# A change to a kernel

A Trainium2 kernel in Tile for eight cores. Each change is traced through the code before it is run; then its result is given, and at the end why.

## The inputs

From the reference program:

~~~python
kernel_name = 'mk_conv_attn_hybrid_d2_conv_nhwc384_r4_77bb5d'
~~~

The reference program's inputs, by name, type and shape, before any split over the cores:

~~~text
x: bfloat16 [8, 32, 32, 96]
L0_conv_Wg: bfloat16 [96, 8]
L0_conv_bg: bfloat16 [8]
L0_conv_W1: bfloat16 [8, 96, 384]
L0_conv_b1: bfloat16 [8, 384]
L0_conv_W2: bfloat16 [8, 384, 96]
L0_conv_b2: bfloat16 [8, 96]
L1_attn_w_attn: bfloat16 [288, 96]
L1_attn_b_attn: bfloat16 [288]
L1_attn_w_proj: bfloat16 [96, 96]
L1_attn_b_proj: bfloat16 [96]
L1_ffn_gate_w: bfloat16 [96, 4]
L1_ffn_gate_b: bfloat16 [4]
L1_ffn_w1: bfloat16 [4, 96, 384]
L1_ffn_b1: bfloat16 [4, 384]
L1_ffn_w2: bfloat16 [4, 384, 96]
L1_ffn_b2: bfloat16 [4, 96]
~~~

## The kernel

This version passes the check below.

~~~python
from contextlib import nullcontext
from concourse import bass, mybir
from concourse.masks import make_identity
from concourse.libnrt import PhysicalAddress, get_dma_mask_from_physical, logical_to_physical_core_id
BF = mybir.dt.bfloat16
F32 = mybir.dt.float32
ACTF = mybir.ActivationFunctionType
ALU = mybir.AluOpType
AX = mybir.AxisListType.X
ENG = mybir.EngineType
def input_shard_spec():
    return {"x": (("core_a", "core_b", "hbm"), None, None, None)}
def kernel(tc, ins, outs):
    nc = tc.nc
    out = outs[0]
    P = 128
    D = 96
    HID = 384
    C = 8
    NE0 = 8
    NE1 = 4
    H = 6
    ins = {k: v[tuple(slice(None) for _ in v.shape)] for k, v in ins.items()}
    out = out[tuple(slice(None) for _ in out.shape)]
    with (
        tc.tile_pool(name="w", bufs=1) as wp,
        tc.tile_pool(name="work", bufs=2) as work,
        tc.tile_pool(name="hbuf", bufs=6) as hp,
        tc.tile_pool(name="pbig", bufs=2, space=bass.MemoryType.PSUM) as pbig,
        tc.tile_pool(name="py", bufs=3, space=bass.MemoryType.PSUM) as py,
        tc.tile_pool(name="psm", bufs=1, space=bass.MemoryType.PSUM) as psm,
        tc.manual_schedule(engines={ENG.Activation, ENG.DVE}),
    ):
        def sm(shape, dt=F32, name="sm"):
            return psm.tile(shape, dt, tag="sm", name=name)
        def yb(shape, dt=F32, name="yb"):
            return py.tile(shape, dt, tag="yb", name=name)
        def mm(o, lhsT, rhs, start=True, stop=True, **kw):
            return nc.tensor.matmul(o, lhsT, rhs, start=start, stop=stop, **kw)
        def blockmask(nblk, per, name):
            t = wp.tile([nblk * per, nblk, D], BF, name=name)
            nc.gpsimd.memset(t[:].rearrange("p a b -> p (a b)").bitcast(F32), 1.0019378662109375)
            nc.gpsimd.affine_select(
                out=t[:], in_=t[:], compare_op=ALU.is_ge, fill=0.0, base=0,
                pattern=[[-per, nblk], [0, D]], channel_multiplier=1,
            )
            nc.gpsimd.affine_select(
                out=t[:], in_=t[:], compare_op=ALU.is_ge, fill=0.0, base=per - 1,
                pattern=[[per, nblk], [0, D]], channel_multiplier=-1,
            )
            return t
        def ones_rows(t, eng):
            eng.memset(t[D : t.shape[0], :].bitcast(F32), 1.0019378662109375)
        x_tok = wp.tile([P, C, D], BF, name="x_tok")
        xf = ins["x"].rearrange("b h w d -> (b h w) d")
        nc.sync.dma_start(out=x_tok[:, 0:4, :], in_=xf[0:512].rearrange("(p c) d -> p c d", c=4))
        nc.scalar.dma_start(
            out=x_tok[:, 4:8, :].rearrange("p (a c) d -> p a c d", a=2),
            in_=xf[512:1024].rearrange("(a p c) d -> p a c d", a=2, c=2),
        )
        w1 = wp.tile([P, NE0, HID], BF, name="w1")
        w1v = ins["L0_conv_W1"].rearrange("e d f -> d e f")
        ones = wp.tile([P, 1], BF, name="ones")
        nc.vector.memset(ones[:], 1.0)
        tbl = wp.tile([P, 1], BF, name="tbl")
        mhalf = wp.tile([P, 8], F32, name="mhalf")
        nc.vector.memset(mhalf[:], -0.5)
        g3 = wp.tile([D, 32, 3], F32, name="g3")
        nc.vector.memset(g3[:], 1.0 / 3072.0)
        nc.vector.memset(w1[D:P].rearrange("p e f -> p (e f)").bitcast(F32), 0.0)
        nc.scalar.dma_start(out=w1[D : D + 1, :, :], in_=ins["L0_conv_b1"].unsqueeze(0))
        wg0 = wp.tile([D + 1, NE0], BF, name="wg0")
        nc.scalar.dma_start(out=wg0[0:D, :], in_=ins["L0_conv_Wg"][:, :])
        nc.sync.dma_start(out=w1[0:D, 0:2, :], in_=w1v[:, 0:2, :])
        nc.scalar.dma_start(out=wg0[D : D + 1, :], in_=ins["L0_conv_bg"].unsqueeze(0))
        nc.scalar.activation(tbl[:], ones[:], ACTF.Gelu)
        w2 = wp.tile([P, NE0, 3, D], BF, name="w2")
        w2v = ins["L0_conv_W2"].rearrange("e (p g) o -> p e g o", g=3)
        nc.scalar.dma_start(out=w2[:, 0:4], in_=w2v[:, 0:4])
        nc.sync.dma_start(out=w1[0:D, 2:8, :], in_=w1v[:, 2:8, :])
        nc.sync.dma_start(out=w2[:, 4:8], in_=w2v[:, 4:8])
        wat = wp.tile([D, 4, D], BF, name="wat")
        nc.sync.dma_start(out=wat[:, 0:3, :], in_=ins["L1_attn_w_attn"].rearrange("(s r) d -> r s d", s=3))
        nc.sync.dma_start(out=wat[:, 3, :], in_=ins["L1_attn_w_proj"][:, :])
        b2r = wp.tile([C * NE0, D], BF, name="b2r")
        nc.sync.dma_start(
            out=b2r[:], in_=ins["L0_conv_b2"].unsqueeze(0).to_broadcast([C, NE0, D])
        )
        waT = wp.tile([D + 1, 4, D], BF, name="waT")
        nc.sync.dma_start(out=waT[D : D + 1, 0:3, :], in_=ins["L1_attn_b_attn"].rearrange("(o s r) -> o s r", o=1, s=3))
        nc.sync.dma_start(out=waT[D : D + 1, 3, :], in_=ins["L1_attn_b_proj"].unsqueeze(0))
        wg1 = wp.tile([D + 1, NE1], BF, name="wg1")
        nc.sync.dma_start(out=wg1[0:D, :], in_=ins["L1_ffn_gate_w"][:, :])
        nc.sync.dma_start(out=wg1[D : D + 1, :], in_=ins["L1_ffn_gate_b"].unsqueeze(0))
        xnT = wp.tile([P, C * P], BF, name="xnT")
        ones_rows(xnT, nc.vector)
        x2T = wp.tile([P, C * P], BF, name="x2T")
        f1 = wp.tile([P, NE1, HID], BF, name="f1")
        nc.vector.memset(f1[D:P].rearrange("p e f -> p (e f)").bitcast(F32), 0.0)
        nc.sync.dma_start(out=f1[0:D, :, :], in_=ins["L1_ffn_w1"].rearrange("e d f -> d e f"))
        nc.sync.dma_start(out=f1[D : D + 1, :, :], in_=ins["L1_ffn_b1"].unsqueeze(0))
        f2 = wp.tile([P, NE1, 3, D], BF, name="f2")
        nc.sync.dma_start(out=f2[:], in_=ins["L1_ffn_w2"].rearrange("e (p g) o -> p e g o", g=3))
        fb2r = wp.tile([4 * NE1, D], BF, name="fb2r")
        nc.sync.dma_start(
            out=fb2r[:], in_=ins["L1_ffn_b2"].unsqueeze(0).to_broadcast([4, NE1, D])
        )
        ones_rows(x2T, nc.vector)
        ident = wp.tile([P, P], BF, name="ident")
        make_identity(nc, ident[:])
        nc.gpsimd.affine_select(
            out=g3[:], in_=g3[:], compare_op=ALU.is_ge, fill=0.0, base=0,
            pattern=[[-3, 32], [0, 3]], channel_multiplier=1,
        )
        nc.gpsimd.affine_select(
            out=g3[:], in_=g3[:], compare_op=ALU.is_ge, fill=0.0, base=2,
            pattern=[[3, 32], [0, 3]], channel_multiplier=-1,
        )
        b2blk = blockmask(C, NE0, "b2blk")
        fb2blk = blockmask(4, NE1, "fb2blk")
        warm = yb([P, 512], F32, "warm")
        for _ in range(5):
            mm(warm[:], ones[:].to_broadcast([P, P]), ones[:].to_broadcast([P, 512]))
        gram = sm([D, D + 1], F32, "gram")
        for i in range(8):
            xc = x_tok[:, i, :]
            mm(gram[:, 0:D], xc, xc, start=(i == 0), stop=(i == 7), skip_group_check=True)
            mm(gram[:, D : D + 1], xc, ones[:], start=False, stop=(i == 7), skip_group_check=True)
        xT_ps = yb([D, C * P], BF, "xT_ps")
        for i in range(8):
            nc.tensor.transpose(xT_ps[:, i * P : (i + 1) * P], x_tok[:, i, :], ident[:])
        junk = work.tile([D, D], F32, name="junk")
        st = work.tile([D, 3], F32, name="st")
        nc.vector.scalar_tensor_tensor(
            out=junk[:], in0=gram[:, 0:D], scalar=1.0, in1=ident[0:D, 0:D],
            op0=ALU.mult, op1=ALU.mult, accum_out=st[:, 1:2],
        )
        nc.vector.tensor_copy(out=st[:, 0:1], in_=gram[:, D : D + 1])
        nc.vector.tensor_scalar(out=st[:, 2:3], in0=gram[:, D : D + 1], scalar1=-1.0, scalar2=None, op0=ALU.mult)
        ones2 = wp.tile([P, 1], BF, name="ones2")
        nc.vector.tensor_copy(out=ones2[0:D], in_=st[:, 0:1])
        nc.vector.memset(ones2[:], 1.0)
        gst_ps = sm([D, 3], F32, "gst_ps")
        mm(gst_ps[:], g3[:].rearrange("p a b -> p (a b)"), st[:])
        for _ in range(4):
            mm(warm[:], ones2[:].to_broadcast([P, P]), ones2[:].to_broadcast([P, 512]))
        gst = work.tile([D, 3], F32, name="gst")
        nc.vector.tensor_copy(out=gst[:], in_=gst_ps[:])
        gvar = work.tile([D, 2], F32, name="gvar")
        nc.vector.scalar_tensor_tensor(
            out=gvar[:, 0:1], in0=gst[:, 0:1], scalar=gst[:, 2:3], in1=gst[:, 1:2],
            op0=ALU.mult, op1=ALU.add,
        )
        nc.vector.tensor_scalar(
            out=gvar[:, 0:1], in0=gvar[:, 0:1], scalar1=0.0, scalar2=1e-5, op0=ALU.max, op1=ALU.add
        )
        nc.gpsimd.tensor_tensor(out=gvar[:, 1:2], in0=gvar[:, 0:1], in1=mhalf[:D, 0:1], op=ALU.pow)
        for hf in range(2):
            hs = slice(hf * 512, hf * 512 + 512)
            nc.vector.tensor_scalar(
                out=xnT[0:D, hs], in0=xT_ps[:, hs], scalar1=gst[:, 2:3], scalar2=gvar[:, 1:2],
                op0=ALU.add, op1=ALU.mult,
            )
        nc.vector.tensor_tensor(
            out=b2blk[:], in0=b2blk[:], in1=b2r[:].unsqueeze(1).to_broadcast([C * NE0, C, D]), op=ALU.mult
        )
        xlT = wp.tile([D + 1, C * P], BF, name="xlT")
        yT = wp.tile([D + 1, C * P], BF, name="yT")
        va = wp.tile([P, C, H, 17], BF, name="va")
        wqk = wp.tile([D + 1, 2, P], BF, name="wqk")
        cbias = wp.tile([P, P], BF, name="cbias")
        kz = wp.tile([P, H, C * P], BF, name="kz")
        hmask = wp.tile([P, H], F32, name="hmask")
        nc.gpsimd.memset(hmask[:], 1.0)
        nc.gpsimd.affine_select(
            out=hmask[:], in_=hmask[:], compare_op=ALU.is_ge, fill=0.0, base=0, pattern=[[-17, H]], channel_multiplier=1,
        )
        nc.gpsimd.affine_select(
            out=hmask[:], in_=hmask[:], compare_op=ALU.is_ge, fill=0.0, base=16, pattern=[[17, H]], channel_multiplier=-1,
        )
        ones_rows(xlT, nc.gpsimd)
        nc.gpsimd.memset(va[:, :, :, 16:17], 1.0)
        nc.gpsimd.memset(wqk[:], 0.0)
        nc.gpsimd.memset(wqk[D : D + 1, 1, 0 : 17 * H].rearrange("p (h d) -> p h d", d=17)[:, :, 0:1], 1.0)
        nc.gpsimd.memset(cbias[:], 0.0)
        nc.gpsimd.affine_select(
            out=cbias[:], in_=cbias[:], compare_op=ALU.is_ge, fill=-1.0e30, base=0,
            pattern=[[1, P]], channel_multiplier=-1,
        )
        nc.gpsimd.memset(kz[:, 0:3].rearrange("p h t -> p (h t)").bitcast(F32), 0.0)
        nc.gpsimd.memset(kz[:, 3:6].rearrange("p h t -> p (h t)").bitcast(F32), 0.0)
        ones_rows(yT, nc.gpsimd)
        lgpad = {}
        for c0, n in ((0, 4), (4, 2), (6, 2)):
            lgpad[c0] = wp.tile([P, n, 8], F32, name="lgpad%d" % c0)
            nc.gpsimd.memset(lgpad[c0][:], -3.0e38)
        acc = wp.tile([P, C, D], F32, name="acc")
        o_sb = wp.tile([P, C, D], BF, name="o_sb")
        gates = {"f": wp.tile([P, C, NE1], F32, name="gf")}
        def top2(lg, nch, E, name):
            m1 = work.tile([P, nch], F32, name=name + "m1")
            nc.vector.tensor_reduce(out=m1[:], in_=lg[:], axis=AX, op=ALU.max)
            l2 = work.tile([P, nch, E], F32, name=name + "l2")
            nc.vector.tensor_tensor(
                out=l2[:], in0=lg[:], in1=m1[:].unsqueeze(2).to_broadcast([P, nch, E]), op=ALU.is_ge
            )
            nc.vector.scalar_tensor_tensor(
                out=l2[:], in0=l2[:], scalar=-3.0e38, in1=lg[:], op0=ALU.mult, op1=ALU.add
            )
            m2 = work.tile([P, nch], F32, name=name + "m2")
            nc.vector.tensor_reduce(out=m2[:], in_=l2[:], axis=AX, op=ALU.max)
            mask = work.tile([P, nch, E], F32, name=name + "mask")
            nc.vector.tensor_tensor(
                out=mask[:], in0=lg[:], in1=m2[:].unsqueeze(2).to_broadcast([P, nch, E]), op=ALU.is_ge
            )
            return m1, m2, mask
        def conv_gates():
            lp = sm([P, C, NE0], F32, "lp")
            for c in range(C):
                mm(lp[:, c, :], xnT[0 : D + 1, c * P : (c + 1) * P], wg0[:])
            lg = work.tile([P, C, NE0], F32, name="clg")
            nc.vector.tensor_copy(out=lg[:], in_=lp[:])
            m1, m2, mask = top2(lg, C, NE0, "c")
            s = work.tile([P, C], F32, name="cs")
            nc.vector.tensor_tensor(out=s[:], in0=m1[:], in1=m2[:], op=ALU.add)
            d = work.tile([P, C, NE0], F32, name="cd")
            nc.vector.scalar_tensor_tensor(
                out=d[:], in0=s[:].unsqueeze(2).to_broadcast([P, C, NE0]), scalar=-0.5, in1=lg[:],
                op0=ALU.mult, op1=ALU.add,
            )
            yield
            t = work.tile([P, C, NE0], F32, name="ct")
            nc.scalar.activation(t[:], d[:], ACTF.Tanh)
            nc.vector.tensor_scalar(out=t[:], in0=t[:], scalar1=0.5, scalar2=0.5, op0=ALU.mult, op1=ALU.add)
            g = work.tile([P, C, NE0], F32, name="cg")
            nc.vector.tensor_tensor(out=g[:], in0=t[:], in1=mask[:], op=ALU.mult)
            gates["c"] = g
        def conv_bias():
            g = gates["c"]
            gb = work.tile([P, C * NE0], BF, name="cgb")
            nc.vector.tensor_copy(out=gb[:], in_=g[:].rearrange("p c e -> p (c e)"))
            gp = sm([C * NE0, P], BF, "gp")
            nc.tensor.transpose(gp[:], gb[:], ident[:])
            gT = work.tile([C * NE0, P], BF, name="cgT")
            nc.vector.tensor_copy(out=gT[:], in_=gp[:])
            gates["bc"] = bc = wp.tile([P, C, D], F32, name="bc")
            for hf in range(2):
                hs = slice(hf * 4, hf * 4 + 4)
                ap = sm([P, 4, D], F32, "ap")
                mm(ap[:], gT[:], b2blk[:, hs, :])
                yield 1
                nc.vector.tensor_tensor(out=bc[:, hs], in0=ap[:], in1=x_tok[:, hs], op=ALU.add)
        def wprep():
            wtp = sm([D, 4, D], BF, "wtp")
            for s in range(4):
                nc.tensor.transpose(wtp[:, s, :], wat[:, s, :], ident[:D, :D])
            nc.vector.tensor_tensor(
                out=fb2blk[:], in0=fb2blk[:], in1=fb2r[:].unsqueeze(1).to_broadcast([4 * NE1, 4, D]), op=ALU.mult
            )
            nc.vector.tensor_copy(out=waT[0:D], in_=wtp[:])
            wv = waT[:, 0:2, :].rearrange("p s (h d) -> p s h d", d=16)
            wo = wqk[:, :, 0 : 17 * H].rearrange("p s (h d) -> p s h d", d=17)
            nc.vector.tensor_scalar(
                out=wo[:, 0, :, 1:17], in0=wv[:, 0], scalar1=0.25, scalar2=None, op0=ALU.mult
            )
            nc.vector.tensor_copy(out=wo[:, 1, :, 1:17], in_=wv[:, 1])
            yield 1
        SAFE = (72.0 / (97.0 * 0.25)) ** 4
        def guard():
            hd16 = wp.tile([D, H, 16], BF, name="hd16")
            nc.gpsimd.memset(hd16[:], 1.0)
            nc.gpsimd.affine_select(
                out=hd16[:], in_=hd16[:], compare_op=ALU.is_ge, fill=0.0, base=0,
                pattern=[[-16, H], [0, 16]], channel_multiplier=1,
            )
            nc.gpsimd.affine_select(
                out=hd16[:], in_=hd16[:], compare_op=ALU.is_ge, fill=0.0, base=15,
                pattern=[[16, H], [0, 16]], channel_multiplier=-1,
            )
            hsum = wp.tile([D, H], F32, name="hsum")
            nc.gpsimd.tensor_copy(out=hsum[:], in_=hd16[:, :, 0])
            yield 2
            gq = sm([D, 2, D], F32, "gq")
            for i in range(2):
                mm(gq[:, i, :], waT[:, i, :], waT[:, i, :], start=i == 0, skip_group_check=True)
            gm = work.tile([D, 2, D], BF, name="gm")
            nc.vector.tensor_tensor(
                out=gm[:], in0=gq[:],
                in1=hd16[:].rearrange("p h d -> p (h d)").unsqueeze(1).to_broadcast([D, 2, D]), op=ALU.mult,
            )
            yield 1
            gp = sm([D, 2, D], F32, "gqk")
            for i in range(2):
                mm(gp[:, i, :], gm[:, i, :], gm[:, 1 - i, :], start=i == 0, skip_group_check=True)
            ga = work.tile([D, D], F32, name="ga")
            nc.vector.tensor_copy(out=ga[:], in_=gp[:, 0, :])
            gj = work.tile([D, D], F32, name="gj")
            gr = work.tile([D, 1], F32, name="gr")
            nc.vector.scalar_tensor_tensor(
                out=gj[:], in0=gp[:, 1, :], scalar=1.0, in1=ga[:], op0=ALU.mult, op1=ALU.mult, accum_out=gr[:],
            )
            yield 1
            gh = sm([1, H], F32, "gh")
            mm(gh[:], gr[:], hsum[:])
            ok = work.tile([1, H], F32, name="ok")
            nc.vector.tensor_scalar(out=ok[:], in0=gh[:], scalar1=SAFE, scalar2=None, op0=ALU.is_le)
            yield 1
            bad = work.tile([1, 1], F32, name="bad")
            nc.vector.tensor_reduce(out=bad[:], in_=ok[:], axis=AX, op=ALU.add)
            flag = wp.tile([1, 1], mybir.dt.int32, name="flag")
            nc.vector.tensor_scalar(
                out=flag[:], in0=bad[:], scalar1=-1.0, scalar2=float(H), op0=ALU.mult, op1=ALU.add
            )
            gates["flag"] = nc.values_load(flag[0:1, 0:1], engines=(ENG.PE, ENG.DVE), min_val=0, max_val=H)
        def shift(c0, n):
            hs = slice(c0 * P, (c0 + n) * P)
            rows = 17 * H
            with tc.If(gates["flag"] > 0):
                mx = work.tile([P, n, H, 2], F32, tag="mx", bufs=1, name="mx")
                nc.vector.memset(mx[:], -3.0e38)
                for h in range(H):
                    qz = work.tile([rows, n * P], BF, tag="qz", bufs=2, name="qz")
                    nc.vector.tensor_scalar(
                        out=qz[:], in0=qf[0:rows, hs], scalar1=hmask[0:rows, h : h + 1], scalar2=None, op0=ALU.mult
                    )
                    for c in range(n):
                        q = c0 + c
                        for i, j0 in enumerate(range(0, q + 1, 4)):
                            js = min(4, q + 1 - j0)
                            rp = sm([P, 4 * P], F32, "rp")
                            mm(rp[:, 0 : js * P], qz[:, c * P : (c + 1) * P], kf[:, j0 * P : (j0 + js) * P],
                               stop=j0 + js <= q, skip_group_check=True)
                            if j0 + js > q:
                                mm(rp[:, (js - 1) * P : js * P], cbias[:], ident[:], start=False, skip_group_check=True)
                            nc.vector.tensor_reduce(
                                out=mx[:, c, h, i : i + 1], in_=rp[:, 0 : js * P], axis=AX, op=ALU.max
                            )
                mn = work.tile([P, n, P], BF, tag="mn", bufs=1, name="mn")
                nc.vector.memset(mn[:], 0.0)
                mv = mn[:, :, 0:rows].rearrange("p c (h d) -> p c h d", d=17)[:, :, :, 0]
                nc.vector.tensor_tensor(out=mv, in0=mx[:, :, :, 0], in1=mx[:, :, :, 1], op=ALU.max)
                nc.vector.tensor_scalar(out=mv, in0=mv, scalar1=-1.0, scalar2=None, op0=ALU.mult)
                sp = sm([P, n * P], F32, "sp")
                mm(sp[:], ident[:], qf[:, hs], stop=False, skip_group_check=True)
                for c in range(n):
                    mm(sp[:, c * P : (c + 1) * P], mn[:, c, :], ident[:], start=False, skip_group_check=True)
                nc.vector.tensor_copy(out=qf[:, hs], in_=sp[:])
        def layernorm(s0, n, dst, name, gaps):
            stt = work.tile([P, n, 6], F32, name=name + "st")
            mvv = work.tile([P, n, 2], F32, name=name + "mv")
            for c in range(n):
                nc.vector.bn_stats(out=stt[:, c, :], in_=acc[:, s0 + c, :])
                if c == 1 and n > 2:
                    yield 1
            for c in range(n):
                nc.vector.bn_aggr(out=mvv[:, c, :], in_=stt[:, c, :])
            ve = work.tile([P, n], F32, name=name + "ve")
            nc.vector.tensor_scalar(out=ve[:], in0=mvv[:, :, 1], scalar1=1e-5, scalar2=None, op0=ALU.add)
            rs = work.tile([P, n], F32, name=name + "rs")
            nc.gpsimd.tensor_tensor(out=rs[:], in0=ve[:], in1=mhalf[:, 0:n], op=ALU.pow)
            yield gaps[0]
            xn = work.tile([P, n, D], BF, name=name + "xn")
            for c in range(n):
                nc.vector.tensor_scalar(
                    out=xn[:, c, :], in0=acc[:, s0 + c, :], scalar1=mvv[:, c, 0:1], scalar2=rs[:, c : c + 1],
                    op0=ALU.subtract, op1=ALU.mult,
                )
                if c == 1 and n > 2:
                    yield 1
            yield gaps[1]
            tp = sm([D, n, P], BF, name + "tp")
            with urgent(s0 if name == "l2" else 0):
                for c in range(n):
                    nc.tensor.transpose(tp[:, c, :], xn[:, c, :], ident[:])
            nc.vector.tensor_copy(out=dst, in_=tp[:])
            yield gaps[2]
        qf = wp.tile([P, C * P], BF, name="qf")
        kf = wp.tile([17 * H, C * P], BF, name="kf")
        def qkv(c0, n, gaps, nk=0, g=2):
            hs = slice(c0 * P, (c0 + n) * P)
            if gaps is not None:
                yield from layernorm(c0, n, xlT[0:D, hs].rearrange("d (p c) -> d c p", c=n), "l1", gaps)
            kp = sm([P, n * P], F32, "kp")
            mm(kp[:], wqk[:, 1, :], xlT[:, hs])
            nc.vector.tensor_copy(out=kf[:, hs], in_=kp[0 : 17 * H, :])
            for h in range(nk):
                nc.vector.tensor_scalar(
                    out=kz[0 : 17 * H, h, hs], in0=kf[:, hs], scalar1=hmask[0 : 17 * H, h : h + 1], scalar2=None,
                    op0=ALU.mult,
                )
            for h in range(nk, H):
                rs = slice(17 * h, 17 * h + 17)
                nc.sync.dma_start(out=kz[rs, h, hs], in_=kf[rs, hs])
            yield g
            qp = sm([P, n * P], F32, "qp")
            mm(qp[:], wqk[:, 0, :], xlT[:, hs])
            nc.vector.tensor_copy(out=qf[:, hs], in_=qp[:])
            yield g
            shift(c0, n)
            yield g
            vp = sm([P, n, D], F32, "vp")
            for c in range(n):
                cc = c0 + c
                mm(vp[:, c, :], xlT[:, cc * P : (cc + 1) * P], waT[:, 2, :])
            nc.vector.tensor_copy(
                out=va[:, c0 : c0 + n, :, 0:16],
                in_=vp[:].rearrange("p c (h d) -> p c h d", h=H),
            )
            yield 1
        def moe_units(s0, n, E, xT, w1t, w2t, gkey, last):
            ts = slice(s0 * P, (s0 + n) * P)
            w = n * P
            per = 1024 // w
            cur = {}
            def make(t):
                items = [divmod(per * t + i, 3) for i in range(per)]
                def produce():
                    hps = pbig.tile([P, 1024], F32, tag="big", name="hps")
                    for i, (e, f) in enumerate(items):
                        wv = w1t[:, e, :].rearrange("p (q g) -> p g q", g=3)
                        mm(hps[:, i * w : i * w + w], wv[:, f, :], xT[:, ts])
                    h = hp.tile([P, 1024], BF, tag="h", name="h")
                    nc.scalar.activation(h[:], hps[:], ACTF.Gelu)
                    cur[t] = h
                def consume():
                    h = cur.pop(t)
                    g = gates[gkey]
                    for i, (e, f) in enumerate(items):
                        if f == 0:
                            cur["y"] = yb([P, n, D], F32, "y")
                        y = cur["y"]
                        for c in range(n):
                            mm(y[:, c, :], h[:, i * w + c * P : i * w + (c + 1) * P], w2t[:, e, f, :],
                               start=(f == 0 and c == 0), stop=(f == 2), skip_group_check=True)
                        if f < 2:
                            continue
                        an = acc[:, s0 : s0 + n]
                        if last and s0 == 6 and e < E - 1:
                            ys = work.tile([P, n, D], BF, tag="ys", bufs=3, name="ys")
                            for c in range(n):
                                nc.scalar.activation(
                                    ys[:, c, :], y[:, c, :], ACTF.Copy, scale=g[:, s0 + c, e : e + 1]
                                )
                            cur.setdefault("ys", []).append(ys)
                            continue
                        if "ys" in cur:
                            bsum = gates["bsum"]
                            for ys in cur["ys"]:
                                mm(bsum[:], ident[:], ys[:], start=False, stop=ys is cur["ys"][-1], skip_group_check=True)
                            nc.vector.tensor_tensor(out=an, in0=an, in1=bsum[:], op=ALU.add)
                        if e < E - (2 if not last else 4 if s0 else 1):
                            split = e == E - (2 if last else 3)
                            if split:
                                tmp = work.tile([P, n, D], F32, tag="part", bufs=2, name="part")
                                cur["part"] = tmp
                            else:
                                tmp = work.tile([P, n, D], F32, tag="tmp", bufs=6, name="tmp")
                            nc.vector.tensor_tensor(
                                out=tmp[:], in0=y[:],
                                in1=g[:, s0 : s0 + n, e : e + 1].to_broadcast([P, n, D]), op=ALU.mult,
                            )
                            hook()
                            if split:
                                continue
                            if not last and e == 0:
                                cur["src"] = gates["bc"][:, s0 : s0 + n] if s0 else tmp[:]
                                if not s0:
                                    continue
                            nc.gpsimd.tensor_tensor(out=an, in0=tmp[:], in1=cur.pop("src", an), op=ALU.add)
                            if not last and not s0 and e == 4:
                                nc.gpsimd.tensor_tensor(out=an, in0=an, in1=gates["bc"][:, 0:n], op=ALU.add)
                            continue
                        dst = (o_sb if last and e == E - 1 else acc)[:, s0 : s0 + n]
                        src = an
                        if not last or not s0:
                            src = cur["part"][:]
                            if last or e == E - 2:
                                dst = src
                        for c in range(n):
                            nc.vector.scalar_tensor_tensor(
                                out=dst[:, c, :], in0=y[:, c, :], scalar=g[:, s0 + c, e : e + 1],
                                in1=src[:, c, :], op0=ALU.mult, op1=ALU.add,
                            )
                            hook()
                        if last and not s0:
                            for c in range(0, n, 2):
                                nc.vector.tensor_tensor(
                                    out=o_sb[:, c : c + 2], in0=src[:, c : c + 2, :], in1=an[:, c : c + 2, :], op=ALU.add
                                )
                                hook()
                        if not last and e == E - 2:
                            nc.vector.tensor_tensor(out=src, in0=src, in1=an, op=ALU.add)
                return produce, consume
            return [make(t) for t in range(E * 3 // per)]
        def urgent(c0):
            return tc.high_priority() if c0 == 6 else nullcontext()
        o_tiles = {}
        last_p = [None]
        def att_units(c0, n, order):
            cur = {"first": True}
            units = []
            banks = []
            for js in order:
                for h in range(H):
                    for j in js:
                        q0 = max(c0, j)
                        w = (c0 + n - q0) * P
                        if not banks or banks[-1][0] + w > 512:
                            banks.append([0, []])
                        banks[-1][1].append((j, h, q0, w, banks[-1][0]))
                        banks[-1][0] += w
            def make(bb):
                total = sum(b[0] for b in bb)
                items = [(j, h, q0, w, o + 512 * i) for i, b in enumerate(bb) for (j, h, q0, w, o) in b[1]]
                assert all(b[0] == 512 for b in bb[:-1])
                key = (bb[0][1][0][0], bb[0][1][0][1], c0)
                def produce():
                    s_ps = pbig.tile([P, 1024], F32, tag="big", name="s_ps")
                    for j, h, q0, w, o in items:
                        mm(s_ps[:, o : o + w], kz[:, h, j * P : (j + 1) * P], qf[:, q0 * P : q0 * P + w],
                           start=o % 512 == 0, stop=j < c0, skip_group_check=True)
                    for b in range(0, total, 512):
                        diag = [o for j, h, q0, w, o in items if j >= c0 and b <= o < b + 512]
                        while diag:
                            k = 1
                            d = P
                            if len(diag) > 1:
                                d = diag[1] - diag[0]
                                while k < len(diag) and diag[k] - diag[k - 1] == d:
                                    k += 1
                            if diag[0] + d * k > b + 512:
                                k = 1
                                d = P
                            ov = s_ps[:, diag[0] : diag[0] + d * k].rearrange("p (k d) -> p k d", d=d)[:, :, 0:P]
                            mm(ov, ident[:], cbias[:].unsqueeze(1).to_broadcast([P, k, P]), start=False,
                               skip_group_check=True)
                            diag = diag[k:]
                    p = hp.tile([P, 1024], BF, tag="h", name="p")
                    nc.scalar.activation(p[:, 0:total], s_ps[:, 0:total], ACTF.Exp)
                    cur[key] = p
                    last_p[0] = p
                def consume():
                    p = cur.pop(key)
                    if cur["first"]:
                        o_tiles[c0] = yb([P, n, H, 17], F32, "o_ps")
                    o_ps = o_tiles[c0]
                    for j, h, q0, w, o in items:
                        for c in reversed(range(q0, c0 + n)):
                            mm(o_ps[:, c - c0, h, :], p[:, o + (c - q0) * P : o + (c - q0 + 1) * P], va[:, j, h, :],
                               start=cur["first"], stop=(j == c), skip_group_check=True)
                            cur["first"] = False
                return produce, consume
            for i in range(0, len(banks), 2):
                units.append(make(banks[i : i + 2]))
            return units
        def att_finish(c0, n, gaps):
            ts = slice(c0 * P, (c0 + n) * P)
            sl = slice(c0, c0 + n)
            o_ps = o_tiles[c0]
            rden = work.tile([P, n, H], F32, name="rden")
            nc.vector.reciprocal(out=rden[:], in_=o_ps[:, :, :, 16])
            y = work.tile([P, n, D], BF, name="yn")
            nc.vector.tensor_tensor(
                out=y[:].rearrange("p c (h d) -> p c h d", h=H), in0=o_ps[:, :, :, 0:16],
                in1=rden[:].unsqueeze(3).to_broadcast([P, n, H, 16]), op=ALU.mult,
            )
            yield gaps[0]
            tp = sm([D, n * P], BF, "ytp")
            if True:
                for c in range(n):
                    nc.tensor.transpose(tp[:, c * P : (c + 1) * P], y[:, c, :], ident[:])
            nc.vector.tensor_copy(out=yT[0:D, ts], in_=tp[:])
            yield gaps[1]
            pp = sm([P, n, D], F32, "pp")
            yv = yT[:, ts].rearrange("d (p c) -> d c p", c=n)
            if True:
                for c in range(n):
                    mm(pp[:, c, :], yv[:, c, :], waT[:, 3, :])
            nc.vector.tensor_tensor(out=acc[:, sl], in0=acc[:, sl], in1=pp[:], op=ALU.add)
            yield from layernorm(
                c0, n, x2T[0:D, ts].rearrange("d (c p) -> d c p", c=n), "l2", gaps[2]
            )
        def ffn_gates(c0, n, gaps, micro):
            sl = slice(c0, c0 + n)
            lp = sm([P, n, NE1], F32, "flg")
            with urgent(c0):
                for c in range(n):
                    mm(lp[:, c, :], x2T[0 : D + 1, (c0 + c) * P : (c0 + c + 1) * P], wg1[:])
            lgp = lgpad[c0]
            lg = lgp[:, :, 0:NE1]
            nc.vector.tensor_copy(out=lg, in_=lp[:])
            mx = work.tile([P, n, 8], F32, name="fmx")
            for c in range(n):
                nc.vector.max(out=mx[:, c, :], in_=lgp[:, c, :])
            d = work.tile([P, n, NE1], F32, name="fd")
            nc.vector.tensor_tensor(
                out=d[:], in0=lg, in1=mx[:, :, 0:1].to_broadcast([P, n, NE1]), op=ALU.subtract
            )
            gx = work.tile([P, 2, n, NE1], F32, name="fgx")
            ex = gx[:, 1]
            yield gaps[0]
            t = work.tile([P, n, NE1], F32, name="ft")
            nc.scalar.activation(t[:], d[:], ACTF.Tanh, scale=0.5)
            mask = work.tile([P, n, NE1], F32, name="fmask")
            nc.vector.tensor_tensor(
                out=mask[:], in0=lg, in1=mx[:, :, 1:2].to_broadcast([P, n, NE1]), op=ALU.is_ge
            )
            yield gaps[1] or micro
            den = work.tile([P, n, NE1], F32, name="fden")
            nc.vector.tensor_scalar(out=den[:], in0=t[:], scalar1=-1.0, scalar2=1.0, op0=ALU.mult, op1=ALU.add)
            yield micro
            nc.vector.reciprocal(out=den[:], in_=den[:])
            yield micro
            nc.vector.scalar_tensor_tensor(
                out=ex, in0=t[:], scalar=1.0, in1=den[:], op0=ALU.add, op1=ALU.mult
            )
            yield micro
            g = gx[:, 0]
            nc.vector.tensor_tensor(out=g, in0=ex, in1=mask[:], op=ALU.mult)
            yield micro
            zs = work.tile([P, 2, n], F32, name="fzs")
            nc.vector.tensor_reduce(out=zs[:], in_=gx[:], axis=AX, op=ALU.add)
            yield micro
            sg = work.tile([P, n], F32, name="fs")
            nc.vector.scalar_tensor_tensor(
                out=sg[:], in0=zs[:, 1], scalar=1e-9, in1=zs[:, 0], op0=ALU.mult, op1=ALU.add
            )
            yield micro
            nc.vector.reciprocal(out=sg[:], in_=sg[:])
            yield micro
            sgb = sg[:].unsqueeze(2).to_broadcast([P, n, NE1])
            gb = work.tile([P, n, NE1], BF, name="fgb")
            nc.vector.tensor_tensor(out=gb[:], in0=g, in1=sgb, op=ALU.mult)
            nc.vector.tensor_tensor(out=gates["f"][:, sl], in0=g, in1=sgb, op=ALU.mult)
            yield gaps[2]
            gp = sm([n * NE1, P], BF, "fgp")
            nc.tensor.transpose(gp[:], gb[:].rearrange("p c e -> p (c e)"), ident[:])
            gt = work.tile([n * NE1, P], BF, name="fgT")
            nc.vector.tensor_copy(out=gt[:], in_=gp[:])
            yield gaps[3]
            ap = sm([P, n, D], F32, "fap")
            mm(ap[:], gt[:], fb2blk[0 : n * NE1, 0:n, :], stop=c0 != 6, skip_group_check=True)
            if c0 == 6:
                gates["bsum"] = ap
                return
            yield gaps[4]
            nc.vector.tensor_tensor(out=acc[:, sl], in0=acc[:, sl], in1=ap[:], op=ALU.add)
            yield 1
        units = []
        starts = []
        for u in (
            moe_units(0, 2, NE0, xnT, w1, w2, "c", False),
            moe_units(2, 2, NE0, xnT, w1, w2, "c", False),
            moe_units(4, 2, NE0, xnT, w1, w2, "c", False),
            moe_units(6, 2, NE0, xnT, w1, w2, "c", False),
            att_units(0, 4, [[0], [1, 3], [2]]),
            att_units(4, 2, [[0], [1], [2], [3], [4], [5]]),
            att_units(6, 2, [[0], [1], [2], [3], [4], [5], [6], [7]]),
            moe_units(0, 4, NE1, x2T, f1, f2, "f", True),
            moe_units(4, 2, NE1, x2T, f1, f2, "f", True),
            moe_units(6, 2, NE1, x2T, f1, f2, "f", True),
        ):
            starts.append(len(units))
            units += u
        n = len(units)
        starts.append(n)
        LOOK = 2
        S = starts
        x4 = xlT[0:D, 0 : 4 * P].rearrange("d (p c) -> d c p", c=4)
        bg = [
            (1, conv_bias(), 5, []),
            (4, wprep(), 12, []),
            (8, guard(), S[3], [1]),
            (S[1] + 1, layernorm(0, 2, x4[:, 0:2, :], "l1", [2, 1, 1]), S[3], []),
            (S[2], layernorm(2, 2, x4[:, 2:4, :], "l1", [2, 1, 1]), S[4], []),
            (S[2], qkv(0, 4, None, 2, 1), S[4], [3, 4]),
            (S[3] + 1, qkv(4, 2, [3, 2, 2], 0, 1), S[5], []),
            (S[4] + 3, qkv(6, 2, [3, 2, 2]), S[6], []),
            (S[5], att_finish(0, 4, [1, 2, [3, 2, 2]]), S[7], []),
            (S[5], ffn_gates(0, 4, [1, 1, 1, 1, 0], 0), S[7], [8]),
            (S[6], att_finish(4, 2, [1, 1, [1, 1, 1]]), S[8], []),
            (S[6], ffn_gates(4, 2, [2, 1, 0, 0, 2], 0), S[8] + 1, [10]),
            (S[7] - 1, att_finish(6, 2, [1, 1, [2, 2, 1]]), S[9], [], True),
            (S[7], ffn_gates(6, 2, [2, 0, 1, 1, 1], "m"), S[9] + LOOK, [12], True),
        ]
        skips = [0] * len(bg)
        done = set()
        micro = set()
        def step(i):
            r = 0
            while r == 0:
                r = next(bg[i][1], None)
            micro.discard(i)
            if r is None:
                done.add(i)
            elif r == "m":
                micro.add(i)
                skips[i] = 0
            else:
                skips[i] = r - 1
        def hook():
            for i in sorted(micro):
                step(i)
        def steps(t, fine):
            for i, b in enumerate(bg):
                if b[0] <= t and i not in done and all(k in done for k in b[3]) and (not fine or len(b) > 4):
                    if skips[i] > 0:
                        skips[i] -= 1
                    else:
                        step(i)
        for u in range(LOOK):
            units[u][0]()
        cg = conv_gates()
        next(cg)
        for t in range(n):
            for i, b in enumerate(bg):
                if b[2] == t + LOOK:
                    for _ in b[1]:
                        pass
                    micro.discard(i)
                    done.add(i)
            if t + LOOK < n:
                units[t + LOOK][0]()
            if t == 0:
                next(cg, None)
            steps(t - 1, True)
            units[t][1]()
            steps(t, False)
            if t + LOOK == S[7] + 1:
                keep = yb([P, 512], F32, "keep")
                pv = last_p[0][:, 0:256].unsqueeze(1).to_broadcast([P, 2, 256])
                for _ in range(4):
                    mm(keep[:], ident[:], pv)
        early = wp.tile([P, 7, 4, D], BF, name="early")
        late = nc.dram_tensor("late", [7, 4 * P, D], BF)
        ov = out.rearrange("r h w d -> r (h w) d")
        groups = [(0, 4), (4, 2), (6, 2)]
        with tc.collective(
            replica_groups=[list(range(8))], shared_outs=[early[:], late[:, :, :]], sems=len(groups)
        ) as cc:
            for arm in tc.SwitchCoreId([ENG.Pool, ENG.SP], n=128):
                rank = arm.logical % 8
                base = arm.logical - rank
                phys0 = logical_to_physical_core_id(base, 0)
                if rank:
                    pa = PhysicalAddress.from_phys(phys0)
                    mask = get_dma_mask_from_physical(int(arm) % 128, phys0)
                    for k, (c0, n) in enumerate(groups):
                        if c0 == 0:
                            dst = early[:, rank - 1]
                        else:
                            dst = late[rank - 1, (c0 - 4) * P : (c0 - 4 + n) * P, :].rearrange("(p c) d -> p c d", c=n)
                        cc.remote_dma(
                            dst, o_sb[:, c0 : c0 + n, :], remote_sem=cc.sems[k],
                            pid=pa.pnc, routing_id=pa.rid, dma_engine_mask=mask,
                        )
                else:
                    cc.wait_entry_barrier(synchronizes=[early[:], late[:, :, :]])
                    total = sum(
                        bin(get_dma_mask_from_physical(logical_to_physical_core_id(base + r, 0), phys0)).count("1")
                        for r in range(1, 8)
                    )
                    for k, (c0, n) in enumerate(groups):
                        ts = slice(c0 * P, (c0 + n) * P)
                        nc.sync.dma_start(
                            out=ov[0, ts].rearrange("(p c) d -> p c d", c=n), in_=o_sb[:, c0 : c0 + n, :]
                        )
                        if c0 == 0:
                            cc.wait_inc(cc.sems[k], total, acquire=[early[:]])
                            nc.sync.dma_start(out=ov[1:8, ts].rearrange("r (p c) d -> p r c d", c=n), in_=early[:])
                        else:
                            src = late[:, (c0 - 4) * P : (c0 - 4 + n) * P, :]
                            cc.wait_inc(cc.sems[k], total, acquire=[src])
                            nc.sync.dma_start(out=ov[1:8, ts], in_=src)
~~~

## The check

Each version is built for the chip and then run in the instruction-level simulator with its race detector on. The run must end, and the outputs must be finite and agree with the reference within bounds. A version can fail by a data race, a semaphore race, a deadlock, NaN or inf, wrong values, a read of memory that it has not written, or a refusal by the build. The simulator fills memory that was never written with NaN and refuses most reads of bytes that still belong to an earlier tile. Tile gives a tile its slot at its first write; tiles of one tag take their slots in the order in which the code first writes them, while other ready work may be reordered; a deadlock over slots is found when the kernel is built. The race detector takes semaphore waits and drains, with what follows from them, as order. Queue order serves between TensorE's matmuls and transposes, except in the row-tile case below; on another engine it does not order a compute instruction's write after an earlier compute instruction's read, whatever the distance. It also counts as data races, when nothing orders them, two engines on one PSUM bank and 32-partition quadrant, reads included; two matmuls from different row tiles of one tiling mode into one bank and quadrant; and two Pool instructions in which different Q7 cores both read or both write the same 16 partitions, the cores being counted from each operand's start partition. A wait on an engine's compute instruction covers its earlier compute instructions. Most reads of SBUF or PSUM bytes last written under another tensor's name are refused, padding included.

## Change 1, to the kernel above

~~~diff
--- before.py
+++ after.py
@@ -679,7 +679,7 @@
             (S[5], att_finish(0, 4, [1, 2, [3, 2, 2]]), S[7], []),
             (S[5], ffn_gates(0, 4, [1, 1, 1, 1, 0], 0), S[7], [8]),
             (S[6], att_finish(4, 2, [1, 1, [1, 1, 1]]), S[8], []),
-            (S[6], ffn_gates(4, 2, [2, 1, 0, 0, 2], 0), S[8] + 1, [10]),
+            (S[6], ffn_gates(4, 2, [2, 1, 0, 0, 5], 0), S[8] + 1, [10]),
             (S[7] - 1, att_finish(6, 2, [1, 1, [2, 2, 1]]), S[9], [], True),
             (S[7], ffn_gates(6, 2, [2, 0, 1, 1, 1], "m"), S[9] + LOOK, [12], True),
         ]
@@ -729,7 +729,7 @@
             if t + LOOK == S[7] + 1:
                 keep = yb([P, 512], F32, "keep")
                 pv = last_p[0][:, 0:256].unsqueeze(1).to_broadcast([P, 2, 256])
-                for _ in range(4):
+                for _ in range(3):
                     mm(keep[:], ident[:], pv)
         early = wp.tile([P, 7, 4, D], BF, name="early")
         late = nc.dram_tensor("late", [7, 4 * P, D], BF)
~~~

### Trace

1. The diff has two hunks.
 - `ffn_gates(4, 2, [2, 1, 0, 0, 5], 0)`: `gaps[4]` goes from 2 to 5. That is the pause between the matmul into `fap` (pool `psm`, tag "sm", `bufs=1`) and the DVE add that reads it into `acc[:, 4:6]`.
 - `for _ in range(3)`: one fewer matmul into `keep` (pool `py`, tag "yb"). Shapes and indices do not change.

2. The second hunk first. `mm(keep[:], ident[:], pv)` uses the defaults `start=True, stop=True`, so each trip overwrites the same bank. No line reads `keep`. Its inputs `ident` and `last_p[0]` are already written. Three trips instead of four remove one overwrite and no wait that another line depends on. Closed.

3. The unit numbers are needed for the first hunk.
 - The conv `moe_units` have `w=256`, `per=4` and 24/4 = 6 units each, so S[1..4] = 6, 12, 18, 24.
 - `att_units(0,4)`: j=0 gives 6 banks, j=1 with j=3 (384+128) gives 6, j=2 gives 3. That is 15 banks, 8 units, S[5]=32.
 - `att_units(4,2)`: five j of 3 banks, then j=5 with 2. That is 17 banks, 9 units, S[6]=41.
 - `att_units(6,2)`: seven j of 3 banks plus 2. That is 23 banks, 12 units, S[7]=53.
 - The FFN units number 6, 3 and 3, so S[8]=59, S[9]=62 and n=65.

4. Entry 10, `att_finish(4, 2, [1, 1, [1, 1, 1]])`, starts at t=41 and steps every t: `yn` at 41, `ytp` at 42, `pp` and statistics at 43, `xn` at 44, `l2tp` at 45. It returns at 46. Entry 11 lists `[10]` and comes later in the same enumeration, so it makes its first step at t=46: `flg`, then `yield gaps[0]` = 2.

5. Entry 11 continues. t=47 is a skip. At t=48 come Tanh and the mask, then `yield gaps[1] or micro` = 1. At t=49, `micro` is 0 and `while r == 0` runs straight through the reciprocals, `fgp`, `fgT` and `mm(ap[:], gt[:], ...)`, stopping at `yield gaps[4]`. With 5, `skips[i] = r - 1` is 4. The skips are used at t=50, 51, 52 and 53, and the add `in1=ap[:]` is emitted at t=54. With the old 2 it was emitted at t=51.

6. Can the fine calls advance entry 11 sooner? `(not fine or len(b) > 4)` excludes it, since its tuple has four members. Can the deadline drain it? `b[2] == t + LOOK` with b[2]=60 fires at t=58, too late to help. So `fap` stays open from t=49 to t=54.

7. Which other "sm" tiles are first written in that window? Entry 9 starts after entry 8 ends at t=44. It emits its own `fap` and the add together at t=48, because its `gaps[4]` is 0, and finishes at 49. Entry 7 is past its deadline. Those close.

8. Entry 12 is `(S[7] - 1, att_finish(6, 2, ...), S[9], [], True)`, with start 52 and no dependencies. At t=52, `steps(52, False)` emits `rden` and `yn` and yields 1: no "sm" tile. At t=53, `steps(t - 1, True)` is `steps(52, True)`. Entry 12 has five members and `skips` 0, so it steps: `tp = sm([D, n * P], BF, "ytp")`, two transposes, then `nc.vector.tensor_copy(out=yT[0:D, ts], in_=tp[:])`. This precedes t=54.

9. Does the slot allow it? `psm` has one buffer for "sm". The first write of `ytp` needs the slot held by entry 11's `fap`, which is freed only after its last accessor, the add of t=54. `tc.manual_schedule(engines={ENG.Activation, ENG.DVE})` keeps DVE in code order, so the add stands behind the `yT` copy. That copy waits for the transposes, the transposes for the slot, the slot for the add, and the add for the copy. The ring closes.

10. Could reordering free it? PE may move other ready work, but the transposes are not ready without the slot, and the two DVE instructions are fixed in order. With the old gap the add came at t=51, two units before `ytp`, so there was no ring.

11. The `keep` hunk is harmless. The longer gap leaves the only "sm" slot occupied when `ytp` is wanted, and the DVE order makes the cycle certain on every schedule. No run begins, so a race or a wrong value cannot come first. The forecast is a slot deadlock found when the kernel is built.

Verdict before the run: it deadlocks (chance of passing: 3 in 100).

### Result

The version deadlocked.

~~~text
concourse.bass_interp.DeadlockException: Deadlock detected!
Tile ytp_1895 (needed by I-1896, InstMatmult from kernel.py::571) is waiting for a slot of tag 'sm' of pool 'psm' (bufs=1); all of that tag's slots are held by fap_1846.
Tile y_2006 (needed by I-2007, InstMatmult from kernel.py::39) is waiting for a slot of tag 'yb' of pool 'py' (bufs=3); all of that tag's slots are held by y_1899, y_1934, y_1978.
If the tiles on a line above must be live at the same time, raise bufs= for their tag or give some of them another tag.
Core 0, ins I-1897, InstMatmult from kernel.py::571 deadlocked waiting for instruction I-1896, InstMatmult from kernel.py::571 to start in instruction I-1897
Core 0, ins I-1898, InstTensorCopy from kernel.py::572 deadlocked waiting for instruction I-1896, InstMatmult from kernel.py::571 to complete in instruction I-1898
Core 0, ins I-1898, InstTensorCopy from kernel.py::572 deadlocked waiting for instruction I-1897, InstMatmult from kernel.py::571 to complete in instruction I-1898
Core 0, ins I-1909, InstMatmult from kernel.py::39 deadlocked waiting for instruction I-1898, InstTensorCopy from kernel.py::572 to complete in instruction I-1909
Core 0, ins I-1909, InstMatmult from kernel.py::39 deadlocked waiting for instruction I-1896, InstMatmult from kernel.py::571 to start in instruction I-1909
Core 0, ins I-1910, InstMatmult from kernel.py::39 deadlocked waiting for instruction I-1898, InstTensorCopy from kernel.py::572 to complete in instruction I-1910
Core 0, ins I-1910, InstMatmult from kernel.py::39 deadlocked waiting for instruction I-1896, InstMatmult from kernel.py::571 to start in instruction I-1910
Core 0, ins I-1910, InstMatmult from kernel.py::39 deadlocked waiting for instruction I-1909, InstMatmult from kernel.py::39 to start in instruction I-1910
Core 0, ins I-1911, InstTensorTensor from kernel.py::579 deadlocked waiting for instruction I-1909, InstMatmult from kernel.py::39 to complete in instruction I-1911
[cut]
~~~

## Trying a fix

Step 9 of the trace found this ring: `ytp_1895` waits for the only "sm" slot, held by `fap_1846`, and the copy I-1898 waits for transposes I-1896 and I-1897. The add must be emitted before `ytp` at t=53; a pause of 3 puts it at t=52, while 4 is too late.

~~~diff
--- before.py
+++ after.py
@@ -680,5 +680,5 @@
             (S[5], ffn_gates(0, 4, [1, 1, 1, 1, 0], 0), S[7], [8]),
             (S[6], att_finish(4, 2, [1, 1, [1, 1, 1]]), S[8], []),
-            (S[6], ffn_gates(4, 2, [2, 1, 0, 0, 5], 0), S[8] + 1, [10]),
+            (S[6], ffn_gates(4, 2, [2, 1, 0, 0, 3], 0), S[8] + 1, [10]),
             (S[7] - 1, att_finish(6, 2, [1, 1, [2, 2, 1]]), S[9], [], True),
             (S[7], ffn_gates(6, 2, [2, 0, 1, 1, 1], "m"), S[9] + LOOK, [12], True),
~~~

With 3, the skips fall at t=50 and t=51, and entry 11 emits the add at t=52, ahead of entry 12's `rden` in the same enumeration. No "sm" tile is first written between `fap` and that add. Units 51 and 52 are attention units, whose `consume` emits no DVE work, so DVE order matches the passing kernel. Slot counts are unchanged, and the pause stays longer than 2. The remaining risk, the three `keep` matmuls, is small. Chance of passing: 96 in 100.

The patched version passed the check.

The run confirms that 3 builds and passes with the three-trip `keep` loop; the patched version was not run on a chip. The patch cures the fault and adds no wait. It gives up two of the three units that the change added to the pause. Starting `att_finish(6, 2, ...)` at `S[7] + 1` is another place where the code would let 5 stand; no run tested that.

## Why change 1 failed

The rule that decides the case comes from the code: `psm` has `bufs=1`, every `sm()` tile shares tag "sm", and `tc.manual_schedule` keeps DVE in code order. A tile's slot is therefore freed only if its last reader does not stand behind a DVE instruction that needs the next tile. Before the change, a `gaps[4]` of 2 put that reader ahead of the next tile's copy.

On a chip. The build stops while the instructions are being ordered, so no program exists and nothing reaches a chip.

The trace in hindsight. The forecast was right. Steps 8 and 9 decided it. Recounted, S[5] to S[9] are 32, 41, 53, 59 and 62, entry 10 ends at t=46, and the old add fell at t=51, as written. The message confirms the holder and the waiter of step 9. The patched version keeps `range(3)` and passes, so the shorter `keep` loop of step 2 is harmless beside the pause of 3. The trace did not name the queue for "yb" slots that the message also prints; that queue is gone in the patched version, which fits a consequence of the same stall.

To carry over. When a pause between a PSUM tile's write and its last read is lengthened in a software schedule with a one-slot tag and a fixed DVE order, count the trip of that read against the trip of the tag's next first write, fine steps included.
